# A change to a kernel

A Trainium2 kernel in raw Bass. Each change is traced through the code before it is run; then its result is given, and at the end why.

## The inputs

From the reference program:

~~~python
kernel_name = 'mk_macaron_d1_jaxref_r8_6b4119'
~~~

The reference program's inputs, by name, type and shape:

~~~text
L0_attn_x: float32 [4, 512, 128]
L0_attn_Wq: float32 [64, 64]
L0_attn_Wk: float32 [64, 64]
L0_attn_Wv: float32 [64, 64]
L0_attn_Wo: float32 [128, 64]
L0_attn_bo: float32 [128]
L0_ffn_Wq: float32 [128, 128]
L0_ffn_Wk_c: float32 [128, 32]
L0_ffn_Wv_c: float32 [128, 32]
L0_ffn_Wk: float32 [32, 128]
L0_ffn_Wv: float32 [32, 128]
L0_ffn_Wo: float32 [128, 128]
L0_ffn_W_shared_in: float32 [128, 512]
L0_ffn_W_shared_out: float32 [256, 128]
L0_ffn_W1_shared: float32 [128, 512]
L0_ffn_W2_experts: float32 [8, 256, 128]
L0_ffn_Wg_gate: float32 [128, 2]
L0_ffn_We_gate: float32 [128, 8]
L0_ffn_group_bias: float32 [2]
L0_ffn_expert_bias: float32 [8]
L0_ffn_norm1_w: float32 [128]
L0_ffn_norm2_w: float32 [128]
~~~

## The kernel

This version passes the check below. Parts that the changes do not touch are left out, as marked.

~~~python
from contextlib import ExitStack
import concourse.bass as bass
from concourse import mybir
import numpy as np
F32 = mybir.dt.float32
BF16 = mybir.dt.bfloat16
ALU = mybir.AluOpType
ACT = mybir.ActivationFunctionType
AX = mybir.AxisListType
B, S, C = 4, 512, 128
TT = S // 128
H = 16
HH = H // 2
G4 = H // 4
LAYERS = 3
UNITS = LAYERS * B
E_GRP, EPG = 2, 4
E = E_GRP * EPG
HID = 256
DC = 32
LN_EPS, RMS_EPS = 1e-5, 1e-6
PARTS = 3
COL = 32
VW = 9
ONE_COL = 8
AUG_RING = 3
MAX_RING, EXP_RING = 3, 2
TILES = H * TT
P_RING = 2
def is_ffn(u):
    return u // B != 1
def ffn_index(u):
    return u if u < B else (B if u < 2 * B else u - B)
def before(u):
    return u - 1 if is_ffn(u - 1) else u - 1 - B
def head_dim(u):
    return C // H if is_ffn(u) else C // 2 // H
def product_rows(u):
    return head_dim(u) * PARTS * PARTS
def stack_dmas(u):
    return 2 * PARTS * PARTS + 1 + (product_rows(u) < product_rows(0))
class Banks:
    def __init__(self):
        self.uses = [0, 0]
        self.last = 1
    def one(self):
        self.last ^= 1
        self.uses[self.last] += 1
        return [(self.last, self.uses[self.last] - 1)]
    def two(self):
        return self.one() + self.one()
def prep_steps(u):
    return [(1, ("norm_stats", u)), (3, ("norm_apply", u)), (5, ("x_transpose", u)), (7, ("qk_project", u, 0)),
            (7, ("qk_split", u, 0)), (9, ("v_project", u)), (12, ("qk_project", u, 1)), (12, ("qk_split", u, 1)),
            (20, ("stack", u))]
def post_steps(u):
    steps = [(0, ("heads_out", u)), (2, ("heads_transpose", u)), (4, ("out_project", u))]
    if not is_ffn(u):
        return steps + [(4, ("unit_out", u))]
    steps += [(5, ("rms_stats", u, 0)), (7, ("rms_apply1", u)), (9, ("x1_transpose", u)), (11, ("logits", u))]
    steps += [(11 + 2 * c, ("mlp_up", u, c)) for c in range(4)]
    steps += [(12 + k, ("router", u, k)) for k in range(8)]
    steps += [(19, ("shared_out", u))]
    steps += [(20 + 2 * t + half, ("expert", u, t, half)) for t in range(TT) for half in range(2)]
    steps += [(29, ("rms_stats", u, 1)), (30, ("rms_apply2", u)), (31, ("unit_out", u))]
    return steps
ONE_BANK = {"x_transpose", "v_project", "heads_transpose", "out_project", "x1_transpose", "logits", "shared_out",
            "expert", "max_rows"}
TWO_BANKS = {"heads_out", "mlp_up"}
def plan():
    order = []
    n_sub = 32
    for t in range(-2, UNITS + 1):
        core = [[] for _ in range(n_sub)]
        for i in range(n_sub):
            for m in (2 * i, 2 * i + 1):
                if 0 <= t < UNITS:
                    core[i].append(("exp_scores", t, m // 4, m % 4))
                if 0 <= t + 1 < UNITS:
                    core[i].append(("max_scores", t + 1, m // TT, m % TT))
        if 0 <= t + 1 < UNITS:
            core[n_sub // 2 - 1].append(("max_parts", t + 1, 0))
            core[n_sub // 2 + 2].append(("max_rows", t + 1, 0))
            core[n_sub - 1].append(("max_parts", t + 1, 1))
        if 0 <= t < UNITS:
            for s in range(n_sub // 2):
                late = core[2 * s + 2 if s < n_sub // 2 - 1 else n_sub - 1]
                late.append(("weigh_v", t, s))
                if s % TT == TT - 1:
                    late.append(("heads_evacuate", t, s // TT))
            core[4].append(("max_rows", t, 1))
        side = []
        if 0 <= t - 1:
            side += post_steps(t - 1)
        if t + 2 < UNITS:
            side += prep_steps(t + 2)
        for i in range(n_sub):
            order += core[i] + [step for place, step in side if place == i]
    banks = Banks()
    out = []
    for step in order:
        name, u = step[0], step[1]
        if name in TWO_BANKS or (name == "qk_project" and is_ffn(u)):
            use = banks.two()
        elif name in ONE_BANK or name == "qk_project":
            use = banks.one()
        else:
            use = []
        out.append((name, u, step[2:], use))
    return out
def macaron(nc, x, w, out):
    steps = plan()
    with ExitStack() as ctx:
        def sb(name, shape, dt=F32):
            return ctx.enter_context(nc.sbuf_tensor(name, shape, dt))
        def sem(name):
            return ctx.enter_context(nc.semaphore(name))
        X = sb("X", [128, B, TT, C])
# ... lines 119 to 124 left out
        parts = sb("parts", [128, 2, PARTS, S], BF16)
        q_aug = sb("q_aug", [128, AUG_RING, H, S], BF16)
        k_aug = sb("k_aug", [128, AUG_RING, H, S], BF16)
# ... lines 128 to 130 left out
        max_parts = sb("max_parts", [128, TT, PARTS, HH], BF16)
        maxT = sb("maxT", [PARTS * HH, S], BF16)
        probs = sb("probs", [128, P_RING, 4, S])
        heads = sb("heads", [128, G4, S])
        denom = sb("denom", [128, TT * H])
        attn = sb("attn", [128, TT, C])
        attnT = sb("attnT", [128, S])
        squares = sb("squares", [128, TT, C], BF16)
# ... lines 139 to 167 left out
        wq = sb("wq", [128, 2, C])
        wk = sb("wk", [128, 2, C])
        wv = sb("wv", [128, C])
        wo = sb("wo", [128, C])
# ... lines 172 to 182 left out
        n2 = sb("n2", [128, C])
        cosT = sb("cosT", [128, S])
        sinT = sb("sinT", [128, S])
        ident = sb("ident", [128, 128])
        identb = sb("identb", [128, 128], BF16)
        pick = {8: sb("pick8", [128, 4 * 9]), 4: sb("pick4", [128, 4 * 5])}
        power = sb("power", [128, TT])
        ones_row = sb("ones_row", [PARTS, 1, S], BF16)
        order0 = sb("order0", [128, TT, EPG])
        ps_max = ctx.enter_context(nc.psum_tensor("ps_max", [128, MAX_RING, S], F32))
        ps_exp = ctx.enter_context(nc.psum_tensor("ps_exp", [128, EXP_RING, S], F32))
        ps_out = ctx.enter_context(nc.psum_tensor("ps_out", [128, S], F32))
        ps = ctx.enter_context(nc.psum_tensor("ps", [128, 2, S], F32))
        scratch = nc.dram_tensor("qk_parts", [2, 2, PARTS, C, S], BF16, kind="Internal").ap()
        scratch_max = nc.dram_tensor("max_parts_rows", [2, PARTS, HH, S], BF16, kind="Internal").ap()
        const_loaded = sem("const_loaded")
        x_loaded = sem("x_loaded")
        fused_done = sem("fused_done")
        fused_copied = sem("fused_copied")
        setup_pool = sem("setup_pool")
        pool_seq = sem("pool_seq")
        dve_seq = sem("dve_seq")
        bank_full = [sem("bank_full0"), sem("bank_full1")]
        bank_free = [sem("bank_free0"), sem("bank_free1")]
        stats_done = sem("stats_done")
        rstd_done = sem("rstd_done")
        src_done = sem("src_done")
        part_done = sem("part_done")
        parts_stored = sem("parts_stored")
        aug_loaded = [sem(f"aug_loaded{i}") for i in range(AUG_RING)]
        max_full = sem("max_full")
        max_done = sem("max_done")
# ... lines 215 to 220 left out
        heads_done = sem("heads_done")
# ... lines 222 to 229 left out
        norm_done = sem("norm_done")
        x_done = sem("x_done")
        stored = sem("stored")
        consts = [
            (wq[:, 0, :], w["ffn_Wq"]), (wo[:, :], w["ffn_Wo"]),
            (kcT[:, 0, :], w["ffn_Wk_cT"]), (kcT[:, 1, :], w["ffn_Wv_cT"]),
            (kv2[:, 0, :], w["ffn_Wk"]), (kv2[:, 1, :], w["ffn_Wv"]),
            (awq[:, 0, :], w["attn_WqT"]), (awq[:, 1, :], w["attn_WkT"]), (awq[:, 2, :], w["attn_WvT"]),
            (awo[:, :], w["attn_WoT"]),
            (w_in[:, 0, :], w["ffn_W_shared_in"]), (w_in[:, 1, :], w["ffn_W1_shared"]),
            (w_out[:, :, :], w["ffn_W_shared_out"].rearrange("(k p) n -> p k n", p=128)),
# ... lines 241 to 245 left out
            (bo[:, 0, :], w["attn_bo"].partition_broadcast(128)),
            (n1[:, :], w["ffn_norm1_w"].partition_broadcast(128)),
            (n2[:, :], w["ffn_norm2_w"].partition_broadcast(128)),
            (cosT[:, :], w["cosT"]), (sinT[:, :], w["sinT"]),
            (ident[:, :], w["ident"]),
            (pick[8][:, :], w["pick8"]), (pick[4][:, :], w["pick4"]),
        ]
        CONST = 16 * len(consts)
        scale = float(np.float32(1) / np.sqrt(np.float32(C // H)))
        uses = {(name, u, *args): use for name, u, args, use in steps}
        def pe_done(engine, *step):
            i, n = uses[step][-1]
            engine.wait_ge(bank_full[i], n + 1)
        def stacked(engine, u):
            engine.wait_ge(aug_loaded[u % AUG_RING], 16 * sum(stack_dmas(v) for v in range(u % AUG_RING, u + 1, AUG_RING)))
        def taken(engine, *step):
            for i, n in uses[step]:
                engine.wait_ge(bank_free[i], n + 1)
        block = ctx.enter_context(nc.Block())
        @block.sync
        def _(sp):
            sp.wait_ge(setup_pool, 1)
            for b in range(B):
                sp.dma_start(X[:, b, :, :], x[b].rearrange("(t p) c -> p t c", p=128)).then_inc(x_loaded, 16)
            for to, of in consts:
                sp.dma_start(to, of).then_inc(const_loaded, 16)
            for name, u, args, use in steps:
                d, r, f = head_dim(u), u % AUG_RING, ffn_index(u)
                rows = H * d
                if name == "qk_split":
                    qk, = args
                    if u >= 2 and qk == 0:
                        stacked(sp, u - 2)
                    sp.wait_ge(part_done, PARTS * (2 * u + qk + 1))
                    sp.dma_start(scratch[u % 2, qk, :, 0:rows, :].rearrange("c p n -> p c n"),
                                 parts[0:rows, qk, :, :]).then_inc(parts_stored, 16)
                elif name == "stack":
                    sp.wait_ge(parts_stored, 16 * 2 * (u + 1))
                    if u == 0:
                        sp.wait_ge(fused_copied, 1)
                    if u >= AUG_RING:
                        sp.wait_ge(exp_full, TILES * (u - AUG_RING + 1))
                    for qk, aug in enumerate((q_aug, k_aug)):
                        v = scratch[u % 2, qk, :, 0:rows, :].rearrange("c (h d) n -> c d h n", d=d)
                        for s in range(PARTS * PARTS):
                            part = s % PARTS if qk else s // PARTS
                            sp.dma_start(aug[d * s:d * s + d, r, :, :], v[part]).then_inc(aug_loaded[r], 16)
                    p0 = product_rows(u)
                    sp.dma_start(k_aug[p0:p0 + PARTS, r, :, :], ones_row[:, :, :].to_broadcast([PARTS, H, S]))\
                        .then_inc(aug_loaded[r], 16)
                    if p0 < product_rows(0):
                        n = product_rows(0) - p0
                        sp.dma_start(k_aug[p0 + PARTS:p0 + PARTS + n, r, :, :],
                                     k_aug[128 - n:128, r, :, :]).then_inc(aug_loaded[r], 16)
                elif name == "max_rows":
                    half, = args
                    taken(sp, "max_rows", u, half)
                    if u:
                        sp.wait_ge(max_loaded[half], 16 * u)
                    sp.dma_start(scratch_max[half].rearrange("c h n -> (c h) n"), maxT[:, :]).then_inc(maxT_stored, 16)
                    sp.wait_ge(maxT_stored, 16 * (2 * u + half + 1))
                    p0 = product_rows(u)
                    sp.dma_start(q_aug[p0:p0 + PARTS, r, half * HH:(half + 1) * HH, :],
                                 scratch_max[half]).then_inc(max_loaded[half], 16)
                elif name == "unit_out" and u // B == LAYERS - 1:
                    b = u % B
                    sp.wait_ge(x_done, u + 1)
                    sp.dma_start(out[b].rearrange("(t p) c -> p t c", p=128), X[:, b, :, :]).then_inc(stored, 16)
            sp.wait_ge(stored, 16 * B)
        @block.tensor
        def _(pe):
            def bank(use):
                i, n = use
                if n:
                    pe.wait_ge(bank_free[i], n)
                return ps[:, i, :]
            pe.wait_ge(const_loaded, CONST)
            for i in range(2):
                pe.matmul(ps_out[:, i * C:(i + 1) * C], kcT[:, i, :], kv2[:, i, :], start=True, stop=True).then_inc(fused_done, 1)
            pe.wait_ge(fused_copied, 1)
            pe.wait_ge(setup_pool, 1)
            for name, u, args, use in steps:
                d, r, b, f, ffn = head_dim(u), u % AUG_RING, u % B, ffn_index(u), is_ffn(u)
                rows = H * d
                if name == "x_transpose":
                    pe.wait_ge(src_done, u + 1)
                    o = bank(use[0])
                    for t in range(TT):
                        mm = pe.transpose(o[0:rows, t * 128:(t + 1) * 128], src[:, b, t, 0:rows], ident[:, :])
                    mm.then_inc(bank_full[use[0][0]], 1)
                elif name == "qk_project":
                    qk, = args
                    taken(pe, "x_transpose", u)
                    if ffn:
                        for i in range(2):
                            o = bank(use[i])
                            pe.matmul(o, (wq, wk)[qk][:, i, :], xT[:, :], start=True, stop=True)\
                              .then_inc(bank_full[use[i][0]], 1)
                    else:
                        pe.matmul(bank(use[0])[0:rows, :], awq[:, qk, :], xT[0:rows, :], start=True, stop=True)\
                          .then_inc(bank_full[use[0][0]], 1)
                elif name == "v_project":
                    taken(pe, "x_transpose", u)
# ... lines 349 to 381 left out
                elif name == "weigh_v":
# ... lines 383 to 387 left out
                    if kt == 0 and u * G4 + g:
                        pe.wait_ge(heads_done, u * G4 + g)
                    for c in range(4):
                        h = 4 * g + c
                        mm = pe.matmul(ps_out[COL * c:COL * c + VW, :], v_aug[:, r, kt, h * VW:(h + 1) * VW],
                                       probs[:, n % P_RING, c, :], start=(kt == 0), stop=(kt == TT - 1))
                    mm.then_inc(out_done, 1)
                elif name == "heads_out":
                    pe.wait_ge(heads_done, G4 * (u + 1))
                    cols = 4 * (d + 1)
                    for i in range(2):
                        o = bank(use[i])
                        for t in range(2):
                            for g in range(G4):
                                c0 = (t * G4 + g) * cols
                                mm = pe.matmul(o[:, c0:c0 + cols],
                                               heads[:, g, (2 * i + t) * 128:(2 * i + t + 1) * 128],
                                               pick[d][:, :], start=True, stop=True)
                        mm.then_inc(bank_full[use[i][0]], 1)
                elif name == "heads_transpose":
                    taken(pe, "heads_out", u)
                    o = bank(use[0])
                    for t in range(TT):
                        mm = pe.transpose(o[0:rows, t * 128:(t + 1) * 128], attn[:, t, 0:rows], ident[:, :])
                    mm.then_inc(bank_full[use[0][0]], 1)
                elif name == "out_project":
                    taken(pe, "heads_transpose", u)
                    o = bank(use[0])
                    for t in range(TT):
                        mm = pe.matmul(o[:, t * C:(t + 1) * C], attnT[0:rows, t * 128:(t + 1) * 128],
                                       wo[:, :] if ffn else awo[:, :], start=True, stop=True)
                    mm.then_inc(bank_full[use[0][0]], 1)
                elif name == "x1_transpose":
                    pe.wait_ge(x1_done, f + 1)
# ... lines 422 to 457 left out
        def _(dve):
            own = [0]
            def seq(ins):
                own[0] += 1
                ins.then_inc(dve_seq, 1)
            def own_wait():
                dve.wait_ge(dve_seq, own[0])
            def full(use):
                i, n = use
                dve.wait_ge(bank_full[i], n + 1)
                return ps[:, i, :]
            seq(dve.memset(q_aug[64:128, :, :, :].bitcast(F32), 0.0))
            dve.wait_ge(const_loaded, CONST)
            dve.wait_ge(fused_done, 2)
            seq(dve.tensor_copy(wk[:, 0, :], ps_out[:, 0:C]))
            own_wait()
            for t in (wq, wk):
                plain = t[:, 0, :].rearrange("p (i e) -> p i e", e=2)
                turned = t[:, 1, :].rearrange("p (i e) -> p i e", e=2)
                seq(dve.tensor_scalar(turned[:, :, 0], plain[:, :, 1], -1.0, None, ALU.mult))
                seq(dve.tensor_copy(turned[:, :, 1], plain[:, :, 0]))
            seq(dve.tensor_copy(identb[:, :], ident[:, :]))
            seq(dve.tensor_scalar(n2[:, :], n2[:, :], 0.5, None, ALU.mult))
            own_wait()
            seq(dve.tensor_copy(wv[:, :], ps_out[:, C:2 * C]))
            own_wait()
            dve.memset(ps_out[:, :], 0.0).then_inc(fused_copied, 1)
            dve.wait_ge(x_loaded, 16 * B)
            for name, u, args, use in steps:
                d, r, b, f, ffn = head_dim(u), u % AUG_RING, u % B, ffn_index(u), is_ffn(u)
                rows = H * d
                if name == "norm_stats":
                    if u >= B:
                        dve.wait_ge(x_done, u - B + 1)
                    if u:
                        dve.wait_ge(src_done, u)
                    for t in range(TT):
                        seq(dve.bn_stats(stats[:, t, :], X[:, b, t, :]))
# ... lines 496 to 499 left out
                            seq(ins)
                    ins.then_inc(stats_done, 1)
                elif name == "norm_apply":
                    dve.wait_ge(rstd_done, u + 1)
                    own_wait()
                    dve.wait_ge(stats_done, u + 1)
                    for t in range(TT):
# ... lines 507 to 509 left out
                elif name == "qk_project" and ffn:
                    qk, = args
                    if u + qk:
                        dve.wait_ge(part_done, PARTS * (2 * u + qk))
                    dve.tensor_tensor(rope_c[:, :], full(use[0]), cosT[:, :], ALU.mult).then_inc(bank_free[use[0][0]], 1)
                    ins = dve.tensor_tensor(rope_s[:, :], full(use[1]), sinT[:, :], ALU.mult)
                    ins.then_inc(bank_free[use[1][0]], 1)
                elif name == "max_scores":
                    h, qt = args
                    n = u * TILES + h * TT + qt
                    if h == 0 and qt == 0 and u >= 2:
                        dve.wait_ge(max_split, 2 * (u - 1))
                    dve.wait_ge(max_full, n + 1)
                    dve.tensor_reduce(maxes[:, u % 2, h // HH, qt, h % HH:h % HH + 1], ps_max[:, n % MAX_RING, :],
                                      AX.X, ALU.max).then_inc(max_done, 1)
                elif name == "heads_out":
                    tiles = [full(use[i])[:, 0:2 * H * (d + 1)].rearrange("p (h e) -> p h e", e=d + 1) for i in range(2)]
                    half = 2 * H
                    for i in range(2):
                        e = d
                        seq(dve.reciprocal(denom[:, i * half:(i + 1) * half].unsqueeze(2), tiles[i][:, :, e:e + 1]))
                    own_wait()
                    if u:
                        taken(dve, "heads_transpose", u - 1)
                    for i in range(2):
                        o = attn[:, 2 * i:2 * i + 2, 0:rows].rearrange("p t (h e) -> p t h e", e=d)
                        ins = dve.tensor_tensor(
                            o, tiles[i].rearrange("p (t h) e -> p t h e", t=2)[:, :, :, 0:d],
                            denom[:, i * half:(i + 1) * half].rearrange("p (t h) -> p t h", t=2).unsqueeze(3)
                            .to_broadcast([128, 2, H, d]), ALU.mult)
                        ins.then_inc(bank_free[use[i][0]], 1)
                elif name == "out_project":
                    o = full(use[0]).rearrange("p (t c) -> p t c", c=C)
                    if ffn:
                        ins = dve.tensor_tensor(src[:, b, :, :], o, src[:, b, :, :], ALU.add)
                        ins.then_inc(bank_free[use[0][0]], 1)
                    else:
                        ins = dve.tensor_tensor(X[:, b, :, :], o, X[:, b, :, :], ALU.add)
                        ins.then_inc(bank_free[use[0][0]], 1)
                elif name == "rms_apply1":
                    dve.wait_ge(rms_done, 2 * f + 1)
# ... lines 551 to 609 left out
        def _(act):
            def full(use):
                i, n = use
                act.wait_ge(bank_full[i], n + 1)
                return ps[:, i, :]
            act.wait_ge(setup_pool, 1)
            for name, u, args, use in steps:
                d, r, b, f, ffn = head_dim(u), u % AUG_RING, u % B, ffn_index(u), is_ffn(u)
                rows = H * d
                if name == "x_transpose":
                    if u:
                        pe_done(act, "v_project", u - 1)
                    ins = act.activation(xT[0:rows, :], full(use[0])[0:rows, :], ACT.Copy)
                    ins.then_inc(bank_free[use[0][0]], 1)
                elif name == "qk_project" and not ffn:
                    qk, = args
                    act.wait_ge(part_done, PARTS * (2 * u + qk))
                    ins = act.activation(qf[0:rows, :], full(use[0])[0:rows, :], ACT.Copy)
                    ins.then_inc(bank_free[use[0][0]], 1)
# ... lines 629 to 641 left out
                elif name == "exp_scores":
                    s, c = args
                    n, step = u * TILES + 4 * s + c, u * 16 + s
                    act.wait_ge(exp_full, n + 1)
                    if c == 0 and step >= P_RING:
                        act.wait_ge(out_done, step - P_RING + 1)
                    act.activation(probs[:, step % P_RING, c, :], ps_exp[:, n % EXP_RING, :], ACT.Exp,
                                   scale=scale).then_inc(exp_done, 1)
                elif name == "heads_evacuate":
                    g, = args
                    act.wait_ge(out_done, u * 16 + TT * (g + 1))
                    if u:
                        pe_done(act, "heads_out", u - 1)
                    act.activation(heads[:, g, :], ps_out[:, :], ACT.Copy).then_inc(heads_done, 1)
                elif name == "heads_transpose":
                    if u:
                        pe_done(act, "out_project", u - 1)
                    ins = act.activation(attnT[0:rows, :], full(use[0])[0:rows, :], ACT.Copy)
                    ins.then_inc(bank_free[use[0][0]], 1)
                elif name == "rms_stats":
                    which, = args
# ... lines 663 to 687 left out
        def _(pool):
            own = [0]
            def seq(ins):
                own[0] += 1
                ins.then_inc(pool_seq, 1)
                return ins
            def own_wait():
                pool.wait_ge(pool_seq, own[0])
            seq(pool.memset(v_aug[:, :, :, :], 0.0))
            own_wait()
            seq(pool.memset(k_aug[64:128, :, :, :].bitcast(F32), 0.0))
            own_wait()
            seq(pool.memset(power[:, :], -0.5))
            seq(pool.memset(ones_row[:, :, :], 1.0))
            for e in range(EPG):
                seq(pool.memset(order0[:, :, e:e + 1], float(e)))
            own_wait()
            ones = v_aug[:, :, :, :].rearrange("p r t (h e) -> p (r t h) e", e=VW)[:, :, ONE_COL:ONE_COL + 1]
            pool.memset(ones, 1.0).then_inc(setup_pool, 1)
            pool.wait_ge(const_loaded, CONST)
            for name, u, args, use in steps:
                d, r, b, f, ffn = head_dim(u), u % AUG_RING, u % B, ffn_index(u), is_ffn(u)
                rows = H * d
# ... lines 711 to 717 left out
                elif name == "qk_split":
                    qk, = args
                    q = qf[0:rows, :]
                    if ffn:
                        taken(pool, "qk_project", u, qk)
                        if u + qk:
                            pool.wait_ge(part_done, PARTS * (2 * u + qk))
                        ins = pool.tensor_tensor(q, rope_c[:, :], rope_s[:, :], ALU.add)
                        seq(ins)
                        own_wait()
                    else:
                        taken(pool, "qk_project", u, qk)
                    if u:
                        pool.wait_ge(parts_stored, 16 * (2 * (u - 1) + qk + 1))
                    h, m, l = (parts[0:rows, qk, c, :] for c in range(PARTS))
                    n = PARTS * (2 * u + qk)
                    pool.tensor_copy(h, q).then_inc(part_done, 1)
                    pool.wait_ge(part_done, n + 1)
                    seq(pool.tensor_tensor(rest[0:rows, :], q, h, ALU.subtract))
                    own_wait()
                    pool.tensor_copy(m, rest[0:rows, :]).then_inc(part_done, 1)
                    pool.wait_ge(part_done, n + 2)
                    pool.tensor_tensor(l, rest[0:rows, :], m, ALU.subtract).then_inc(part_done, 1)
                elif name == "max_parts":
                    half, = args
                    pool.wait_ge(max_done, u * TILES + TILES // 2 * (half + 1))
                    if u + half:
                        pe_done(pool, "max_rows", *((u, 0) if half else (u - 1, 1)))
# ... lines 746 to 834 left out
                elif name == "unit_out":
# ... lines 836 to 839 left out
                        pool.tensor_tensor(X[:, b, :, :], X[:, b, :, :], src[:, b, :, :], ALU.add).then_inc(x_done, 1)
                    else:
                        taken(pool, "out_project", u)
                        pool.tensor_tensor(X[:, b, :, :], X[:, b, :, :], bo[:, :, :].to_broadcast([128, TT, C]), ALU.add)\
                            .then_inc(x_done, 1)
_PLAIN = ["ffn_Wq", "ffn_Wo", "ffn_Wk", "ffn_Wv", "ffn_W_shared_in", "ffn_W1_shared", "ffn_W_shared_out",
          "ffn_W2_experts", "ffn_Wg_gate", "ffn_We_gate", "ffn_group_bias", "ffn_expert_bias", "ffn_norm1_w",
          "ffn_norm2_w", "attn_bo"]
_TURNED = ["ffn_Wk_c", "ffn_Wv_c", "attn_Wq", "attn_Wk", "attn_Wv", "attn_Wo"]
def shape_constants():
    dh = C // H
    inv = (1.0 / np.power(np.float32(10000.0), np.arange(0, dh, 2, dtype=np.float32) / np.float32(dh))).astype(np.float32)
    ang = np.arange(S, dtype=np.float32)[:, None] * inv[None, :]
    rows = (np.arange(C) % dh) // 2
    out = {"cosT": np.cos(ang).T[rows], "sinT": np.sin(ang).T[rows], "ident": np.eye(128)}
    for d in (8, 4):
        pick = np.zeros((128, 4, d + 1))
        for c in range(4):
            for e in range(d):
                pick[COL * c + e, c, e] = 1
            pick[COL * c + ONE_COL, c, d] = 1
        out[f"pick{d}"] = pick.reshape(128, -1)
    out = {k: np.ascontiguousarray(v, dtype=np.float32) for k, v in out.items()}
    return out
def kernel(**inputs):
    import concourse.bacc as _bacc
    from concourse.bass_utils import run_bass_kernel_spmd as _run
    nc = _bacc.Bacc("TRN2", target_bir_lowering=False, num_devices=1)
    arrays = {"x": np.ascontiguousarray(inputs["L0_attn_x"])}
    for name in _PLAIN:
        arrays[name] = np.ascontiguousarray(inputs["L0_" + name])
    for name in _TURNED:
        arrays[name + "T"] = np.ascontiguousarray(np.transpose(inputs["L0_" + name]))
    arrays.update(shape_constants())
    aps, feed = {}, {}
    for name, a in arrays.items():
        feed[f"in_{name}_dram"] = a
        aps[name] = nc.dram_tensor(f"in_{name}_dram", a.shape, mybir.dt.from_np(a.dtype), kind="ExternalInput").ap()
    out = nc.dram_tensor("out_0_dram", (B, S, C), F32, kind="ExternalOutput").ap()
    macaron(nc, aps.pop("x"), aps, out)
    r = _run(nc, [feed], core_ids=[0])
    return r.results[0]["out_0_dram"]
~~~

## The check

Each version is built for the chip and then run in the instruction-level simulator with its race detector on. The run must end, and the outputs must be finite and agree with the reference within bounds. A version can fail by a data race, a semaphore race, a deadlock, NaN or inf, wrong values, a read of memory that it has not written, or a refusal by the build. The simulator fills memory that was never written with NaN and refuses most reads of bytes that still belong to an earlier tile.

## Change 1, to the kernel above

~~~diff
--- before.py
+++ after.py
@@ -26,6 +26,7 @@
 AUG_RING = 3
 MAX_RING, EXP_RING = 3, 2
 TILES = H * TT
+MAX_LATE = 10
 P_RING = 2
 def is_ffn(u):
     return u // B != 1
@@ -54,7 +55,8 @@
             (7, ("qk_split", u, 0)), (9, ("v_project", u)), (12, ("qk_project", u, 1)), (12, ("qk_split", u, 1)),
             (20, ("stack", u))]
 def post_steps(u):
-    steps = [(0, ("heads_out", u)), (2, ("heads_transpose", u)), (4, ("out_project", u))]
+    steps = [(t // 2, ("heads_out", u, t)) for t in range(TT)]
+    steps += [(3, ("heads_transpose", u)), (4, ("out_project", u))]
     if not is_ffn(u):
         return steps + [(4, ("unit_out", u))]
     steps += [(5, ("rms_stats", u, 0)), (7, ("rms_apply1", u)), (9, ("x1_transpose", u)), (11, ("logits", u))]
@@ -65,37 +67,39 @@
     steps += [(29, ("rms_stats", u, 1)), (30, ("rms_apply2", u)), (31, ("unit_out", u))]
     return steps
 ONE_BANK = {"x_transpose", "v_project", "heads_transpose", "out_project", "x1_transpose", "logits", "shared_out",
-            "expert", "max_rows"}
-TWO_BANKS = {"heads_out", "mlp_up"}
+            "expert", "max_rows", "heads_out"}
+TWO_BANKS = {"mlp_up"}
 def plan():
     order = []
     n_sub = 32
+    first_place = -2 * n_sub
+    places = [[] for _ in range((UNITS + 4) * n_sub)]
+    def put(place, *step):
+        places[place - first_place].append(step)
+    for i in range(UNITS * n_sub):
+        for m in range(2 * (i % n_sub), 2 * (i % n_sub) + 2):
+            put(i, "exp_scores", i // n_sub, m // 4, m % 4)
+    for u in range(UNITS):
+        start = (u - 1) * n_sub + MAX_LATE
+        for m in range(TILES):
+            put(start + m // 2, "max_scores", u, m // TT, m % TT)
+        for half in range(2):
+            put(start + n_sub // 2 * (half + 1) - 1, "max_parts", u, half)
+            put(start + n_sub // 2 * (half + 1) + (1, 4)[half], "max_rows", u, half)
+        for s in range(n_sub // 2):
+            late = u * n_sub + min(2 * s + 2, n_sub - 1)
+            put(late, "weigh_v", u, s)
+            if s % TT == TT - 1:
+                put(late, "heads_evacuate", u, s // TT)
     for t in range(-2, UNITS + 1):
-        core = [[] for _ in range(n_sub)]
-        for i in range(n_sub):
-            for m in (2 * i, 2 * i + 1):
-                if 0 <= t < UNITS:
-                    core[i].append(("exp_scores", t, m // 4, m % 4))
-                if 0 <= t + 1 < UNITS:
-                    core[i].append(("max_scores", t + 1, m // TT, m % TT))
-        if 0 <= t + 1 < UNITS:
-            core[n_sub // 2 - 1].append(("max_parts", t + 1, 0))
-            core[n_sub // 2 + 2].append(("max_rows", t + 1, 0))
-            core[n_sub - 1].append(("max_parts", t + 1, 1))
-        if 0 <= t < UNITS:
-            for s in range(n_sub // 2):
-                late = core[2 * s + 2 if s < n_sub // 2 - 1 else n_sub - 1]
-                late.append(("weigh_v", t, s))
-                if s % TT == TT - 1:
-                    late.append(("heads_evacuate", t, s // TT))
-            core[4].append(("max_rows", t, 1))
         side = []
         if 0 <= t - 1:
             side += post_steps(t - 1)
         if t + 2 < UNITS:
             side += prep_steps(t + 2)
-        for i in range(n_sub):
-            order += core[i] + [step for place, step in side if place == i]
+        for place, step in side:
+            put(t * n_sub + place, *step)
+    order = [step for place in places for step in place]
     banks = Banks()
     out = []
     for step in order:
@@ -132,7 +136,7 @@
         maxT = sb("maxT", [PARTS * HH, S], BF16)
         probs = sb("probs", [128, P_RING, 4, S])
         heads = sb("heads", [128, G4, S])
-        denom = sb("denom", [128, TT * H])
+        denom = sb("denom", [128, TT, H])
         attn = sb("attn", [128, TT, C])
         attnT = sb("attnT", [128, S])
         squares = sb("squares", [128, TT, C], BF16)
@@ -185,7 +189,6 @@
         sinT = sb("sinT", [128, S])
         ident = sb("ident", [128, 128])
         identb = sb("identb", [128, 128], BF16)
-        pick = {8: sb("pick8", [128, 4 * 9]), 4: sb("pick4", [128, 4 * 5])}
         power = sb("power", [128, TT])
         ones_row = sb("ones_row", [PARTS, 1, S], BF16)
         order0 = sb("order0", [128, TT, EPG])
@@ -195,11 +198,14 @@
         ps = ctx.enter_context(nc.psum_tensor("ps", [128, 2, S], F32))
         scratch = nc.dram_tensor("qk_parts", [2, 2, PARTS, C, S], BF16, kind="Internal").ap()
         scratch_max = nc.dram_tensor("max_parts_rows", [2, PARTS, HH, S], BF16, kind="Internal").ap()
-        const_loaded = sem("const_loaded")
+        early_loaded = sem("early_loaded")
+        late_loaded = sem("late_loaded")
         x_loaded = sem("x_loaded")
         fused_done = sem("fused_done")
         fused_copied = sem("fused_copied")
-        setup_pool = sem("setup_pool")
+        ones_set = sem("ones_set")
+        q_cleared = sem("q_cleared")
+        k_cleared = sem("k_cleared")
         pool_seq = sem("pool_seq")
         dve_seq = sem("dve_seq")
         bank_full = [sem("bank_full0"), sem("bank_full1")]
@@ -230,10 +236,15 @@
         norm_done = sem("norm_done")
         x_done = sem("x_done")
         stored = sem("stored")
-        consts = [
-            (wq[:, 0, :], w["ffn_Wq"]), (wo[:, :], w["ffn_Wo"]),
+        early = [
+            (X[:, 0, :, :], x[0].rearrange("(t p) c -> p t c", p=128)),
             (kcT[:, 0, :], w["ffn_Wk_cT"]), (kcT[:, 1, :], w["ffn_Wv_cT"]),
             (kv2[:, 0, :], w["ffn_Wk"]), (kv2[:, 1, :], w["ffn_Wv"]),
+            (ident[:, :], w["ident"]), (wq[:, 0, :], w["ffn_Wq"]),
+            (cosT[:, :], w["cosT"]), (sinT[:, :], w["sinT"]),
+        ]
+        late = [
+            (wo[:, :], w["ffn_Wo"]),
             (awq[:, 0, :], w["attn_WqT"]), (awq[:, 1, :], w["attn_WkT"]), (awq[:, 2, :], w["attn_WvT"]),
             (awo[:, :], w["attn_WoT"]),
             (w_in[:, 0, :], w["ffn_W_shared_in"]), (w_in[:, 1, :], w["ffn_W1_shared"]),
@@ -246,11 +257,8 @@
             (bo[:, 0, :], w["attn_bo"].partition_broadcast(128)),
             (n1[:, :], w["ffn_norm1_w"].partition_broadcast(128)),
             (n2[:, :], w["ffn_norm2_w"].partition_broadcast(128)),
-            (cosT[:, :], w["cosT"]), (sinT[:, :], w["sinT"]),
-            (ident[:, :], w["ident"]),
-            (pick[8][:, :], w["pick8"]), (pick[4][:, :], w["pick4"]),
         ]
-        CONST = 16 * len(consts)
+        EARLY, LATE = 16 * len(early), 16 * len(late)
         scale = float(np.float32(1) / np.sqrt(np.float32(C // H)))
         uses = {(name, u, *args): use for name, u, args, use in steps}
         def pe_done(engine, *step):
@@ -264,11 +272,12 @@
         block = ctx.enter_context(nc.Block())
         @block.sync
         def _(sp):
-            sp.wait_ge(setup_pool, 1)
-            for b in range(B):
+            for to, of in early:
+                sp.dma_start(to, of).then_inc(early_loaded, 16)
+            for b in range(1, B):
                 sp.dma_start(X[:, b, :, :], x[b].rearrange("(t p) c -> p t c", p=128)).then_inc(x_loaded, 16)
-            for to, of in consts:
-                sp.dma_start(to, of).then_inc(const_loaded, 16)
+            for to, of in late:
+                sp.dma_start(to, of).then_inc(late_loaded, 16)
             for name, u, args, use in steps:
                 d, r, f = head_dim(u), u % AUG_RING, ffn_index(u)
                 rows = H * d
@@ -281,8 +290,9 @@
                                  parts[0:rows, qk, :, :]).then_inc(parts_stored, 16)
                 elif name == "stack":
                     sp.wait_ge(parts_stored, 16 * 2 * (u + 1))
-                    if u == 0:
-                        sp.wait_ge(fused_copied, 1)
+                    if u < 2:
+                        sp.wait_ge(q_cleared, u + 1)
+                        sp.wait_ge(k_cleared, u + 1)
                     if u >= AUG_RING:
                         sp.wait_ge(exp_full, TILES * (u - AUG_RING + 1))
                     for qk, aug in enumerate((q_aug, k_aug)):
@@ -319,11 +329,9 @@
                 if n:
                     pe.wait_ge(bank_free[i], n)
                 return ps[:, i, :]
-            pe.wait_ge(const_loaded, CONST)
+            pe.wait_ge(early_loaded, EARLY)
             for i in range(2):
                 pe.matmul(ps_out[:, i * C:(i + 1) * C], kcT[:, i, :], kv2[:, i, :], start=True, stop=True).then_inc(fused_done, 1)
-            pe.wait_ge(fused_copied, 1)
-            pe.wait_ge(setup_pool, 1)
             for name, u, args, use in steps:
                 d, r, b, f, ffn = head_dim(u), u % AUG_RING, u % B, ffn_index(u), is_ffn(u)
                 rows = H * d
@@ -336,6 +344,8 @@
                 elif name == "qk_project":
                     qk, = args
                     taken(pe, "x_transpose", u)
+                    if u == 0 and qk == 0:
+                        pe.wait_ge(fused_copied, 1)
                     if ffn:
                         for i in range(2):
                             o = bank(use[i])
@@ -393,19 +403,17 @@
                                        probs[:, n % P_RING, c, :], start=(kt == 0), stop=(kt == TT - 1))
                     mm.then_inc(out_done, 1)
                 elif name == "heads_out":
-                    pe.wait_ge(heads_done, G4 * (u + 1))
-                    cols = 4 * (d + 1)
-                    for i in range(2):
-                        o = bank(use[i])
-                        for t in range(2):
-                            for g in range(G4):
-                                c0 = (t * G4 + g) * cols
-                                mm = pe.matmul(o[:, c0:c0 + cols],
-                                               heads[:, g, (2 * i + t) * 128:(2 * i + t + 1) * 128],
-                                               pick[d][:, :], start=True, stop=True)
-                        mm.then_inc(bank_full[use[i][0]], 1)
+                    t, = args
+                    if t == 0:
+                        pe.wait_ge(heads_done, G4 * (u + 1))
+                    if u == 0 and t == 0:
+                        pe.wait_ge(late_loaded, LATE)
+                    o = bank(use[0])
+                    for g in range(G4):
+                        mm = pe.transpose(o[:, g * 128:(g + 1) * 128], heads[:, g, t * 128:(t + 1) * 128], ident[:, :])
+                    mm.then_inc(bank_full[use[0][0]], 1)
                 elif name == "heads_transpose":
-                    taken(pe, "heads_out", u)
+                    taken(pe, "heads_out", u, TT - 1)
                     o = bank(use[0])
                     for t in range(TT):
                         mm = pe.transpose(o[0:rows, t * 128:(t + 1) * 128], attn[:, t, 0:rows], ident[:, :])
@@ -466,29 +474,16 @@
                 i, n = use
                 dve.wait_ge(bank_full[i], n + 1)
                 return ps[:, i, :]
-            seq(dve.memset(q_aug[64:128, :, :, :].bitcast(F32), 0.0))
-            dve.wait_ge(const_loaded, CONST)
-            dve.wait_ge(fused_done, 2)
-            seq(dve.tensor_copy(wk[:, 0, :], ps_out[:, 0:C]))
-            own_wait()
-            for t in (wq, wk):
-                plain = t[:, 0, :].rearrange("p (i e) -> p i e", e=2)
-                turned = t[:, 1, :].rearrange("p (i e) -> p i e", e=2)
-                seq(dve.tensor_scalar(turned[:, :, 0], plain[:, :, 1], -1.0, None, ALU.mult))
-                seq(dve.tensor_copy(turned[:, :, 1], plain[:, :, 0]))
-            seq(dve.tensor_copy(identb[:, :], ident[:, :]))
-            seq(dve.tensor_scalar(n2[:, :], n2[:, :], 0.5, None, ALU.mult))
-            own_wait()
-            seq(dve.tensor_copy(wv[:, :], ps_out[:, C:2 * C]))
-            own_wait()
-            dve.memset(ps_out[:, :], 0.0).then_inc(fused_copied, 1)
-            dve.wait_ge(x_loaded, 16 * B)
+            dve.memset(q_aug[64:128, 0, :, :].bitcast(F32), 0.0).then_inc(q_cleared, 1)
+            dve.wait_ge(early_loaded, EARLY)
             for name, u, args, use in steps:
                 d, r, b, f, ffn = head_dim(u), u % AUG_RING, u % B, ffn_index(u), is_ffn(u)
                 rows = H * d
                 if name == "norm_stats":
                     if u >= B:
                         dve.wait_ge(x_done, u - B + 1)
+                    if u == 1:
+                        dve.wait_ge(x_loaded, 16 * (B - 1))
                     if u:
                         dve.wait_ge(src_done, u)
                     for t in range(TT):
@@ -500,6 +495,19 @@
                             seq(ins)
                     ins.then_inc(stats_done, 1)
                 elif name == "norm_apply":
+                    if u == 0:
+                        dve.wait_ge(fused_done, 2)
+                        seq(dve.tensor_copy(wk[:, 0, :], ps_out[:, 0:C]))
+                        own_wait()
+                        for t in (wq, wk):
+                            plain = t[:, 0, :].rearrange("p (i e) -> p i e", e=2)
+                            turned = t[:, 1, :].rearrange("p (i e) -> p i e", e=2)
+                            seq(dve.tensor_scalar(turned[:, :, 0], plain[:, :, 1], -1.0, None, ALU.mult))
+                            seq(dve.tensor_copy(turned[:, :, 1], plain[:, :, 0]))
+                        seq(dve.tensor_copy(identb[:, :], ident[:, :]))
+                        seq(dve.tensor_copy(wv[:, :], ps_out[:, C:2 * C]))
+                        own_wait()
+                        dve.memset(ps_out[:, :], 0.0).then_inc(fused_copied, 1)
                     dve.wait_ge(rstd_done, u + 1)
                     own_wait()
                     dve.wait_ge(stats_done, u + 1)
@@ -514,6 +522,8 @@
                     dve.tensor_tensor(rope_c[:, :], full(use[0]), cosT[:, :], ALU.mult).then_inc(bank_free[use[0][0]], 1)
                     ins = dve.tensor_tensor(rope_s[:, :], full(use[1]), sinT[:, :], ALU.mult)
                     ins.then_inc(bank_free[use[1][0]], 1)
+                    if u == 0 and qk == 1:
+                        dve.memset(q_aug[64:128, 1:, :, :].bitcast(F32), 0.0).then_inc(q_cleared, 1)
                 elif name == "max_scores":
                     h, qt = args
                     n = u * TILES + h * TT + qt
@@ -523,21 +533,18 @@
                     dve.tensor_reduce(maxes[:, u % 2, h // HH, qt, h % HH:h % HH + 1], ps_max[:, n % MAX_RING, :],
                                       AX.X, ALU.max).then_inc(max_done, 1)
                 elif name == "heads_out":
-                    tiles = [full(use[i])[:, 0:2 * H * (d + 1)].rearrange("p (h e) -> p h e", e=d + 1) for i in range(2)]
-                    half = 2 * H
-                    for i in range(2):
-                        e = d
-                        seq(dve.reciprocal(denom[:, i * half:(i + 1) * half].unsqueeze(2), tiles[i][:, :, e:e + 1]))
-                    own_wait()
-                    if u:
+                    t, = args
+                    if u == 0 and t == 0:
+                        dve.wait_ge(late_loaded, LATE)
+                        seq(dve.tensor_scalar(n2[:, :], n2[:, :], 0.5, None, ALU.mult))
+                    tile = full(use[0]).rearrange("p (h e) -> p h e", e=COL)
+                    seq(dve.reciprocal(denom[:, t, :].unsqueeze(2), tile[:, :, ONE_COL:ONE_COL + 1]))
+                    own_wait()
+                    if u and t == 0:
                         taken(dve, "heads_transpose", u - 1)
-                    for i in range(2):
-                        o = attn[:, 2 * i:2 * i + 2, 0:rows].rearrange("p t (h e) -> p t h e", e=d)
-                        ins = dve.tensor_tensor(
-                            o, tiles[i].rearrange("p (t h) e -> p t h e", t=2)[:, :, :, 0:d],
-                            denom[:, i * half:(i + 1) * half].rearrange("p (t h) -> p t h", t=2).unsqueeze(3)
-                            .to_broadcast([128, 2, H, d]), ALU.mult)
-                        ins.then_inc(bank_free[use[i][0]], 1)
+                    ins = dve.tensor_tensor(attn[:, t, 0:rows].rearrange("p (h e) -> p h e", e=d), tile[:, :, 0:d],
+                                            denom[:, t, :].unsqueeze(2).to_broadcast([128, H, d]), ALU.mult)
+                    ins.then_inc(bank_free[use[0][0]], 1)
                 elif name == "out_project":
                     o = full(use[0]).rearrange("p (t c) -> p t c", c=C)
                     if ffn:
@@ -612,7 +619,7 @@
                 i, n = use
                 act.wait_ge(bank_full[i], n + 1)
                 return ps[:, i, :]
-            act.wait_ge(setup_pool, 1)
+            act.wait_ge(ones_set, 1)
             for name, u, args, use in steps:
                 d, r, b, f, ffn = head_dim(u), u % AUG_RING, u % B, ffn_index(u), is_ffn(u)
                 rows = H * d
@@ -651,7 +658,7 @@
                     g, = args
                     act.wait_ge(out_done, u * 16 + TT * (g + 1))
                     if u:
-                        pe_done(act, "heads_out", u - 1)
+                        pe_done(act, "heads_out", u - 1, TT - 1)
                     act.activation(heads[:, g, :], ps_out[:, :], ACT.Copy).then_inc(heads_done, 1)
                 elif name == "heads_transpose":
                     if u:
@@ -695,16 +702,16 @@
                 pool.wait_ge(pool_seq, own[0])
             seq(pool.memset(v_aug[:, :, :, :], 0.0))
             own_wait()
-            seq(pool.memset(k_aug[64:128, :, :, :].bitcast(F32), 0.0))
-            own_wait()
             seq(pool.memset(power[:, :], -0.5))
             seq(pool.memset(ones_row[:, :, :], 1.0))
             for e in range(EPG):
                 seq(pool.memset(order0[:, :, e:e + 1], float(e)))
             own_wait()
             ones = v_aug[:, :, :, :].rearrange("p r t (h e) -> p (r t h) e", e=VW)[:, :, ONE_COL:ONE_COL + 1]
-            pool.memset(ones, 1.0).then_inc(setup_pool, 1)
-            pool.wait_ge(const_loaded, CONST)
+            pool.memset(ones, 1.0).then_inc(ones_set, 1)
+            pool.wait_ge(ones_set, 1)
+            pool.memset(k_aug[64:128, 0, :, :].bitcast(F32), 0.0).then_inc(k_cleared, 1)
+            pool.wait_ge(k_cleared, 1)
             for name, u, args, use in steps:
                 d, r, b, f, ffn = head_dim(u), u % AUG_RING, u % B, ffn_index(u), is_ffn(u)
                 rows = H * d
@@ -738,6 +745,10 @@
                     pool.tensor_copy(m, rest[0:rows, :]).then_inc(part_done, 1)
                     pool.wait_ge(part_done, n + 2)
                     pool.tensor_tensor(l, rest[0:rows, :], m, ALU.subtract).then_inc(part_done, 1)
+                    if u == 0 and qk == 1:
+                        pool.wait_ge(part_done, n + 3)
+                        pool.memset(k_aug[64:128, 1:, :, :].bitcast(F32), 0.0).then_inc(k_cleared, 1)
+                        pool.wait_ge(k_cleared, 2)
                 elif name == "max_parts":
                     half, = args
                     pool.wait_ge(max_done, u * TILES + TILES // 2 * (half + 1))
@@ -840,6 +851,8 @@
                         pool.tensor_tensor(X[:, b, :, :], X[:, b, :, :], src[:, b, :, :], ALU.add).then_inc(x_done, 1)
                     else:
                         taken(pool, "out_project", u)
+                        if u == B:
+                            pool.wait_ge(late_loaded, LATE)
                         pool.tensor_tensor(X[:, b, :, :], X[:, b, :, :], bo[:, :, :].to_broadcast([128, TT, C]), ALU.add)\
                             .then_inc(x_done, 1)
 _PLAIN = ["ffn_Wq", "ffn_Wo", "ffn_Wk", "ffn_Wv", "ffn_W_shared_in", "ffn_W1_shared", "ffn_W_shared_out",
@@ -852,13 +865,6 @@
     ang = np.arange(S, dtype=np.float32)[:, None] * inv[None, :]
     rows = (np.arange(C) % dh) // 2
     out = {"cosT": np.cos(ang).T[rows], "sinT": np.sin(ang).T[rows], "ident": np.eye(128)}
-    for d in (8, 4):
-        pick = np.zeros((128, 4, d + 1))
-        for c in range(4):
-            for e in range(d):
-                pick[COL * c + e, c, e] = 1
-            pick[COL * c + ONE_COL, c, d] = 1
-        out[f"pick{d}"] = pick.reshape(128, -1)
     out = {k: np.ascontiguousarray(v, dtype=np.float32) for k, v in out.items()}
     return out
 def kernel(**inputs):
~~~

### Trace

1. The diff in order, without judgement.
- `MAX_LATE = 10`; `heads_out` becomes four steps, two at place 0 and two at place 1. `heads_transpose` moves to place 3, and `heads_out` takes one bank.
- `plan()` uses absolute places. Max steps shift by 10 places, and `max_rows` moves for both halves.
- `denom` is reshaped to [128, TT, H]; `pick` goes.
- `const_loaded` splits into `early_loaded`/`late_loaded`; `setup_pool` splits into `ones_set`/`k_cleared`, and `q_cleared` is new. X[:, 0] joins `early`.
- SP loses its first wait, and `stack` gets new waits. PE starts on `EARLY` and takes `fused_copied` at `qk_project(0,0)`.
- PE `heads_out` becomes transposes through `ident`. DVE setup moves into `norm_apply(0)`. Both aug memsets split into slot 0 and slots 1 and 2.
- DVE `heads_out` works per t; ACT's first wait is renamed; Pool's wait for `const_loaded` goes, and Pool waits for `LATE` at `u == B`.

2. Plan range. `first_place` = -64 and there are (12+4)*32 = 512 lists. The largest place is t=12, i=31: 415, index 479. The smallest is t=-2, i=1: index 3. No index wraps round.

3. Max pipeline, with `start = (u-1)*32+10`. For u=0, `max_scores` runs at places -22..9, `max_parts` at -7 and 9, and `max_rows` at -5 and 14. For u=5 it runs at 138..169, with `max_parts` at 153 and 169 and `max_rows` at 155 and 174. For u=11, `max_rows` half 1 is at 366. Does exp of heads 8..15 come too early? `exp_scores` s=8 means m=32, so place 32u+16, after 32u+14. Half 0 is needed at 32u and its rows are sent at 32u-5. The PE wait on `max_loaded` is left out; the old order put half 1 at place 4 after its exp steps, so that wait cannot have stood at s=0.

4. Do the max steps wait on something later? `max_parts(u,0)` needs `max_done` 64u+32: m=31 lies at start+15, inserted before it. `max_parts(u,1)` needs 64u+64: m=63 at start+31, likewise. `max_parts(u,0)` also needs `max_rows(u-1,1)`, at 32(u-1)+14 against 32(u-1)+25. DVE at unit u needs `max_split` 2*(u-1), all from unit u-2 and earlier. Unit u ends at 32u+9 and unit u+1 begins at 32u+10, so n still rises by one across units and `ps_max` slots n%3 keep their order.

5. Stack against ring reuse. `stack(u)` is at 32(u-2)+20 and `max_scores(u)` starts at 32(u-1)+10. Overwriting slot u%3 waits for `exp_full` 64*(u-2), all exp matmuls of unit u-3, finished by place 32(u-2)-1 in the common order. The late max rows of u-3 landed before its heads 8..15 could be computed. The slot is free.

6. Bank order. All engines traverse one list. PE's `bank` waits `bank_free[i] >= n` before use n, and each use gets one free increment, since `ins.then_inc(bank_free[use[0][0]], 1)` now stands once per t. t=0 and t=1 alternate banks, and t=2 waits for the earlier use of its bank. Every wait found points at the same or an earlier step; no cycle appears.

7. Transpose arithmetic. For fixed t, heads[:, g, t*128:(t+1)*128] lands at o[:, g*128:(g+1)*128]. Partition 32c+j becomes column 128g+32c+j, and `(h e)` with e=32 gives h=4g+c, e=j. The sum is at j=8=`ONE_COL` for both d=8 and d=4, the values at 0:d. All four blocks fill 512 fp32, exactly one 2 KiB bank. Are rows 9..31 of each quadrant NaN? `dve.memset(ps_out[:, :], 0.0)` covers them, and PE passes `fused_copied` in `qk_project(0,0)` long before `weigh_v`. They are finite.

8. `attn` and `denom`. The reciprocal writes denom[:, t, :], then `own_wait()` stands before its reader. Each op has only one PSUM input. WAR on attn: the t=0 wait for `heads_transpose(u-1)` precedes all four writes on one engine. PE's `taken` names only t=3's bank; does t=2's write escape? The Trainium skill's TensorE page calls the DVE queue strict FIFO. Moreover t=3's multiply starts after `own_wait()` on a reciprocal behind t=2's multiply. t=3's increment follows those. The next overwrite of heads waits `pe_done(act, "heads_out", u - 1, TT - 1)`, PE's last of four, and the same skill page has matmuls complete in program order.

9. Early constants. The list has nine entries, EARLY=144. The fused matmuls read `kcT`, `kv2`; x_transpose reads `ident`; DVE reads X[:, 0], `wq`, `cosT`, `sinT` after its own wait. `norm_stats(1)` waits x_loaded 48, the three remaining batches. All names are covered.

10. Late constants. PE waits for LATE at `heads_out(0,0)`, place 32. `wo` is read at place 36, the MLP from 43, `awq` for unit 4 from t=2. DVE waits before scaling `n2`, before `rms_apply1`. Pool has no early wait for LATE: are biases exposed? The router starts at place 44 and depends on logits that PE produces after its LATE wait. The exact router waits are left out. `bo` has its own wait at u=4.

11. Moved DVE setup. `wk` copied from ps_out, `own_wait()`, then turned halves, `identb`, `wv`, `own_wait()`, memset. PE finished both fused matmuls (`fused_done` 2) and cannot write ps_out until `weigh_v`; x_transpose uses `ps`, another bank. `qk_project` (place 7 of t=-2), `v_project` (9) and `max_rows` all come after `fused_copied`. No bank is shared with a concurrent engine.

12. Is there a cycle at start? x_transpose(0) waits `src_done`, from `norm_apply(0)`, whose setup needs only the fused matmuls PE issues before its loop. ACT needs `ones_set`, which Pool gives without any DMA. It resolves.

13. Clearing. `stack(0)` waits q_cleared 1 and k_cleared 1. Slot 0 is cleared on 64:128 before rows 0:72 and 72:75 are stacked. `stack(1)` waits 2 for both; DVE gives its second after `qk_project(0,1)`, Pool after part_done 6 (n=3, n+3=6), both place 12 of t=-2. `stack(2)` follows on SP. For attention, rows 92:128 of k_aug are copied over 39:75 and remain zero, because other stacks stop at row 75. Slices `[64:128, 1:, :, :]` keep 512 bf16 last, so the bitcast is even. Pool's `ones_row` is complete before `ones_set`, which Pool awaits before `k_cleared`. Closed on both buffers.

14. Removed waits. SP's old `setup_pool` guarded `ones_row`, replaced by k_cleared. PE's guard on `v_aug` comes through ACT, which waits `ones_set` before adding v. SBUF shrinks by `pick`.

15. Weighing. No fault follows from the printed lines. The riskiest new access is the late arrival of half 1's max rows in q_aug, closed by place 14 against exp at 16; next is Pool's use of late constants, closed through PE's `pe.wait_ge(late_loaded, LATE)` and the dependency chain. The forecast is a pass, with residual doubt over omitted Pool and PE waits.

Verdict before the run: it passes the check (chance of passing: 86 in 100).

### Result

The version failed with a semaphore race.

~~~text
SemaphoreRace: Pool (I-11246) waits for semaphore $118 parts_stored >= 16, which can be met by SP (I-82) (incremented it to 16) and also by SP (I-84) (incremented it to 32): on hardware the wait may pass after either.
~~~

## Trying a fix

Pool's wait for `parts_stored` >= 16 is the one in `qk_split` at u=1, qk=0: 16*(2*0+0+1). It counts only the store of (0,0), I-82. SP issues the store of (0,1), I-84, without waiting for I-82, so its increments may fill the 16 while `parts` half 0 is still being read. Earlier, `max_scores(0)` from place -32 waited for `stack(0)`, which follows `parts_stored` >= 32; DVE's `qk_project(1,0)` at -25 carried that to Pool. `MAX_LATE = 10` moves the first `max_scores` to -22, behind Pool's wait. The same happens at every qk=0 with u >= 1. Pool must wait for both stores of unit u-1, 32*u. For qk=1 the formula already gives 32*u. Correcting this wait leaves the schedule and both stores alone.

~~~diff
--- before.py
+++ after.py
@@ -736,5 +736,5 @@
                         taken(pool, "qk_project", u, qk)
                     if u:
-                        pool.wait_ge(parts_stored, 16 * (2 * (u - 1) + qk + 1))
+                        pool.wait_ge(parts_stored, 16 * 2 * u)
                     h, m, l = (parts[0:rows, qk, c, :] for c in range(PARTS))
                     n = PARTS * (2 * u + qk)
~~~

At qk=0 the wait counts every store issued before unit u's own, and the next store follows Pool's later `part_done`. At qk=1 the uncounted store (u,0) follows SP's `stack(u-1)` wait for 32*u. No deadlock is added: store (u-1,1) and its Pool split are earlier steps. Space is unchanged. The main doubt is another ordering that the old place of `max_scores` gave, now hidden in left-out lines. Chance of passing: 80 in 100.

The patched version passed the check.

The pass confirms that the longer wait removes the reported race and adds no deadlock; the patched version was not run on a chip. It cures the fault but asks for slightly more than `parts` half 0 needs: Pool's q split of unit u now also names the k store of unit u-1, which the old chain through `stack(0)` would already have ordered at u=1. The try's sentence "The same happens at every qk=0 with u >= 1" is too wide. For u >= 2, SP sends `max_rows(u-2, 0)` at 32(u-3)+27, after its `stack(u-1)` wait for 32*u at 32(u-3)+20. The exp matmuls of unit u-2, from 32(u-2), need those rows and come before `qk_project(u, 0)` at 32(u-2)+7, on which Pool waits. So both stores are already ahead of Pool's wait there, provided that PE's left-out exp lines wait for `max_loaded`. Only u=1 has no such earlier unit, and it is the only wait that the message reports. That `max_scores(0)` "waited for `stack(0)`" is a guess at left-out PE lines. No other printed place needs mending.

## Why change 1 failed

For a wait for at least a count, an increment that it did not count is safe when it is ordered after the wait, or after the increments that the wait counted. The second store was ordered after neither, and nothing in the new order put both stores ahead of the wait. Before the change, the likely protection was the chain through `stack(0)` and the scores, which put both stores ahead of the wait.

A chip could be harmed: the Trainium skill's DMA page says that two in-flight DMAs sharing a semaphore can fill a count before the first lands. How often that would happen is not known.

The trace in hindsight. No step visited `pool.wait_ge(parts_stored, 16 * (2 * (u - 1) + qk + 1))`. Step 3 had the deciding number, `max_scores` of unit 0 at -22, but compared it only with exp and max steps. Steps 4 and 14 then treated ordering as a matter of waits that exist or were removed; the order that other engines had supplied through the old interleaving was never listed. Step 15's pass rested on that gap. Setting -22 beside `qk_project(1,0)` at -32+7 = -25, and the threshold beside the two unordered stores, would have shown the exposed wait. The patched version raises that threshold and leaves the places as they are.

Step 2 is also wrong in a number: the smallest used place is -64+1 = -63, which is index 1, not 3. Its conclusion about the range stands.

To carry over. When a reschedule delays one stream of steps past another, recheck each wait that does not count every increment of its semaphore. Ask what orders each uncounted increment after the wait or after the counted increments, or which chain puts them all ahead of the wait, and whether that order still holds.
